# A change to a kernel

A Trainium2 kernel in raw Bass. Each change is traced through the code before it is run; then its result is given, and at the end why.

## The inputs

From the reference program:

~~~python
kernel_name = 'mk_flamingo_gated_d2_seqx_r8_c8ef26'
~~~

The reference program's inputs, by name, type and shape:

~~~text
x: float32 [64, 64, 128]
ctx_2048: float32 [64, 64, 256]
mask_BxS2_if0: int32 [64, 64]
g_xattn: float32 [2]
g_ffn: float32 [2]
L0_xattn_w_qkv: float32 [384, 128]
L0_xattn_w_proj: float32 [128, 128]
L0_xattn_b_proj: float32 [128]
L0_ffn_gate_w: float32 [128, 8]
L0_ffn_sh_gate: float32 [128, 256]
L0_ffn_sh_up: float32 [128, 256]
L0_ffn_sh_down: float32 [256, 128]
L0_ffn_rt_gate: float32 [8, 128, 256]
L0_ffn_rt_up: float32 [8, 128, 256]
L0_ffn_rt_down: float32 [8, 256, 128]
L1_xattn_W_in: float32 [128, 128]
L1_xattn_b_in: float32 [128]
L1_xattn_g_res: float32 [128]
L1_xattn_g_init: float32 [256]
L1_ffn_router_w: float32 [8, 128]
L1_ffn_router_b: float32 [8]
L1_ffn_expert_w: float32 [8, 128, 128]
L1_ffn_expert_b: float32 [8, 128]
~~~

## The kernel

This version passes the check below. Parts that the changes do not touch are left out, as marked.

~~~python
from contextlib import ExitStack
import numpy as np
import concourse.bass as bass
from concourse import mybir
F32 = mybir.dt.float32
F16 = mybir.dt.float16
BF16 = mybir.dt.bfloat16
I32 = mybir.dt.int32
U32 = mybir.dt.uint32
ALU = mybir.AluOpType
ACT = mybir.ActivationFunctionType
AX = mybir.AxisListType
ds = bass.ds
P = 128
CREDIT = 2
TURN = 4
EPS = 1e-5
class Tile:
    def __init__(self, n, turn=None, unroll=TURN):
        self.n, self.turn = n, turn
        self.t = n if turn is None else n + unroll * turn
        self.pair = n // 2 if turn is None else n // 2 + unroll // 2 * turn
        self.quad = n // 4 if turn is None else n // 4 + turn
        self.par, self.slot = n % 2, n % 4
    def cols(self, width):
        return ds(self.t * width, width)
    def done(self, per_tile=1, event=0):
        return (self.t + CREDIT) * per_tile + event + 1
    def freed(self, per_tile=1, event=0, back=None):
        back = CREDIT * per_tile if back is None else back
        return (self.t + CREDIT) * per_tile + event + 1 - back
    def quad_done(self, per_quad=1, event=0):
        return (self.quad + 1) * per_quad + event + 1
    def quad_freed(self, per_quad=1, event=0):
        return self.quad * per_quad + event + 1
def walk(eng, tiles, depth, step, before_loop=None, unroll=TURN, early=None, drain=None):
    first = -(-depth // unroll) * unroll
    assert tiles % unroll == 0 and tiles > first
    def peeled(s):
        step(lambda lag: Tile(s - lag) if 0 <= s - lag < tiles else None)
    for s in range(first):
        peeled(s)
        if early:
            early(s)
    if before_loop:
        before_loop()
    with eng.Fori(0, (tiles - first) // unroll) as turn:
        for k in range(unroll):
            step(lambda lag: Tile(first + k - lag, turn, unroll))
    for s in range(tiles, tiles + depth):
        peeled(s)
        if drain:
            drain(s - tiles)
def walk_flat(tiles, depth, step):
    for s in range(tiles + depth):
        step(lambda lag: Tile(s - lag) if 0 <= s - lag < tiles else None)
def flamingo_gated_two_layers(nc, x, ctx_k, ctx_v_swapped, consts, gates, w_qkv, w_proj, b_proj, gate_w,
                              sh_gate_up, sh_down, rt_gate_up, rt_down, patch_mask, w_in, b_in, g_res, g_init,
                              router_w, router_b, expert_w, expert_b, out):
    NT = x.shape[1] // P
    D = P
    H, HD = 16, 8
    HG, G = 4, 4
    SEQ = 64
    E = 8
    FF = 256
    PAIRS = P // SEQ
    NS = (NT * P + E * (P - 1)) // P
    NS += -NS % TURN
    CT = 4
    NC = NT // CT
    EARLY = NC // 2
    LAGS = 6
    REGION = NT * P + P
    SPARE = NS - NT
    DW = D + 1
    AHEAD = 3
    with ExitStack() as ctx:
        def sb(name, shape, dt=F32):
            return ctx.enter_context(nc.sbuf_tensor(name, shape, dt))
        def sem(name):
            return ctx.enter_context(nc.semaphore(name))
        X = sb("X", [P, NT * D])
        CK = sb("CK", [P, NT * D])
        CV = sb("CV", [P, NT * D])
        VALL = sb("VALL", [P, NT * DW])
        CW = [P, P, P, P, E, E, NS, 1, SEQ, TURN * E, HG]
        CO = [sum(CW[:i]) for i in range(len(CW))]
# ... lines 89 to 99 left out
        st = sb("st", [P, 2, 6])
        mv = sb("mv", [P, 2, 2])
        ve = sb("ve", [P, 2])
        rstd = sb("rstd", [P, 2])
        xn = sb("xn", [P, 2, D])
        xnT = sb("xnT", [P, 2, P])
        stack = sb("stack", [P, 2, 3, H, 32], F16)
        qc = sb("qc", [P, G, P], F16)
        kt = sb("kt", [P, 4, 2, G, P], F16)
        vp = sb("vp", [P, 2, 2, H, 32])
        arena = sb("arena", [P, NT * D])
        negm = sb("negm", [P, 2, HG, G], F16)
        mT = sb("mT", [H, 2, P], F16)
        qbd = arena[:, 0:4 * G * HG * P // 2].bitcast(F16).rearrange("p (s g h t) -> p s g h t", s=4, g=G, h=HG)
        pexp = sb("pexp", [P, 4, 512])
        oS = sb("oS", [P, 2, 512])
# ... lines 116 to 119 left out
        def twin(k):
            return spare[:, k * 2 * D:(k + 1) * 2 * D].rearrange("p (s d) -> p s d", s=2)
        XN2 = VALL.rearrange("p (t d) -> p t d", d=DW)
        XNT = sb("XNT", [P, NT * P])
# ... lines 124 to 132 left out
        before = sb("before", [P, 1, E], BF16)
# ... lines 134 to 160 left out
        YS = sb("YS", [P, 4, D])
        ssk = sb("ssk", [P, NT])
        ssv = sb("ssv", [P, 2, NT])
        crms = sb("crms", [P, NT])
        ginit4 = sb("ginit4", [P, CT * D])
        binB4 = sb("binB4", [P, CT * D])
        pm_i = sb("pm_i", [SEQ, SEQ], I32)
        ends16 = sb("ends16", [SEQ, 2, SEQ], BF16)
        pm = sb("pm", [SEQ, 4, SEQ])
        pcmp = kt[0:SEQ].rearrange("p s b g t -> p (s b g t)").bitcast(BF16).rearrange("p (a b) -> p a b", a=SEQ)
        winT = sb("winT", [P, D])
        gres = sb("gres", [P, 1])
        rw1 = sb("rw1", [P, 64])
        rb1 = sb("rb1", [P, E])
        w1 = sb("w1", [P, E * D])
        b1 = sb("b1", [E, D])
# ... lines 177 to 193 left out
        def shared_act(c, i):
            return pexp[:, 2 * (c % 2) + i, :] if c < EARLY else pexp[:, 2 + i, :]
        def shared_sg(c, i):
            return sg[:, i, :] if c < EARLY else late_sg[:, i, :]
        def gate_bank(c, i):
            return 2 * i if c < EARLY else 4
        def down_bank(c):
            return 4 + c % 2 if c < EARLY else 6
        pick = zeros[:, 0:2 * CT * P].rearrange("p (s t) -> p s t", s=2)
        plug = XNT[:, 0:NT * SEQ]
        DP = CV
# ... lines 205 to 210 left out
        z = vp.rearrange("p s b h c -> p s (b h c)").rearrange("p s (e t) -> p s e t", e=E)
        ROWS = E * REGION + SPARE * P
        sorted_x = nc.dram_tensor("sorted_x", (ROWS, DW), F32).ap()
        sorted_y = nc.dram_tensor("sorted_y", (NS * P, D), F32).ap()
        plugs = nc.dram_tensor("plugs", (NT * PAIRS, SEQ), F32).ap()
        PS = ctx.enter_context(nc.psum_tensor("PS", [P, 8, 512], F32))
        def hi_twice(par, w):
            at = stack[:, par, w, :, 0:16 if w == 0 else 32].rearrange("p h (c d) -> p h c d", c=2)
            return at[:, :, :, 0:8]
        def twice_over(src):
            return src.unsqueeze(2).to_broadcast([P, H, 2, HD])
        def bank16(b):
            return PS[:, b, :].bitcast(F16)
        TILE_CHUNKS = [(0, 2), (2, 8), (8, NT)]
        x_in = [sem(f"x_in{c}") for c in range(3)]
        ck_in = [sem(f"ck_in{c}") for c in range(3)]
        cv_in = [sem(f"cv_in{c}") for c in range(3)]
        consts_in = sem("consts_in")
# ... lines 229 to 236 left out
        S = {n: sem("a_" + n) for n in names.split()}
# ... lines 238 to 282 left out
        def arrived(eng, sems, tile):
            if tile is not None and tile.turn is None:
                for c, (lo, _) in enumerate(TILE_CHUNKS):
                    if tile.n == lo:
                        eng.wait_ge(sems[c], 16)
                        eng.nop(nofuse=True)
        def quad_credit(eng, *entries):
            for name, per_quad in entries:
                eng.sem_inc(S[name], per_quad)
        def credit(eng, *entries):
            for name, per_tile in entries:
                eng.sem_inc(S[name], CREDIT * per_tile)
        @block.sync
        def _(sp):
            sp.dma_start(X[:, 0:2 * D], x[:, 0:2 * D]).then_inc(x_in[0], 16)
            sp.dma_start(cst[:], consts).then_inc(consts_in, 16)
            sp.dma_start(CK[:, 0:2 * D], ctx_k[:, 0:2 * D]).then_inc(ck_in[0], 16)
            sp.dma_start(wqkv[:], w_qkv).then_inc(weights_in, 16)
            sp.dma_start(gate[:], gates).then_inc(consts_in, 16)
            sp.dma_start(pm_i[:], patch_mask).then_inc(mask_in, 16)
            sp.dma_start(wproj[:], w_proj).then_inc(weights_in, 16)
            sp.dma_start(bproj[:], b_proj).then_inc(weights_in, 16)
            sp.dma_start(gatew[:], gate_w).then_inc(weights_in, 16)
            for c in range(3):
                lo, hi = TILE_CHUNKS[c]
                if c:
                    sp.dma_start(X[:, lo * D:hi * D], x[:, lo * D:hi * D]).then_inc(x_in[c], 16)
                    sp.dma_start(CK[:, lo * D:hi * D], ctx_k[:, lo * D:hi * D]).then_inc(ck_in[c], 16)
                sp.dma_start(CV[:, lo * D:hi * D], ctx_v_swapped[:, lo * D:hi * D]).then_inc(cv_in[c], 16)
            for dst, src in ((shgu, sh_gate_up),):
                sp.dma_start(dst[:], src).then_inc(more_in, 16)
            def step(stage):
                a = stage(3)
                if a:
                    sp.wait_ge(S["max_kept"], a.done())
                    for hg in range(HG):
                        sp.dma_start(qbd[32 * hg + 24:32 * hg + 25, a.slot, :, hg, :],
                                     mT[HG * hg:HG * hg + G, a.par, :]).then_inc(shift_placed[a.par], 16)
            walk(sp, NT, LAGS, step)
            sp.wait_ge(tails_known, 1)
            for e in range(E):
                tail = sp.value_load(cnti[0:1, 0, e:e + 1], min_val=0, max_val=ROWS - P)
                sp.dma_start(sorted_x[ds(tail, P)], zeros[:, 0:DW]).then_inc(tails_zero, 16)
            sp.wait_ge(rows_known, 1)
            sp.wait_ge(spare_zero, 16)
            sp.wait_ge(tails_zero, 16 * E)
            sp.wait_ge(scattered, 16 * NT)
            def load_and_store(stage):
                l, d = stage(0), stage(7)
                if l:
                    if not (l.turn is None and l.n < 4):
                        sp.wait_ge(S["e_acted"], l.freed(back=4))
                    row = sp.value_load(rows_of[0:1, ds(l.t, 1)], min_val=0, max_val=ROWS - P)
                    sp.dma_start(xs[:, l.slot, :], sorted_x[ds(row, P)]).then_inc(xs_in[l.slot], 16)
                if d:
                    sp.wait_ge(S["e_kept"], d.done())
                    sp.dma_start(sorted_y[ds(d.t * P, P)], YS[:, d.slot, :]).then_inc(stored[d.slot], 16)
            walk(sp, NS, 7, load_and_store)
            def store_out(stage):
                o = stage(12)
                if o:
                    sp.wait_ge(S["l_out_ready"], o.done())
                    sp.dma_start(out[:, o.cols(D)], X[:, o.cols(D)]).then_inc(out_done, 16)
            walk(sp, NT, 12, store_out)
            sp.wait_ge(out_done, 16 * NT)
        @block.gpsimd
        def _(pool):
# ... lines 350 to 357 left out
            pool.memset(two_eps[:, 1:2], EPS)
            pool.memset(minus[:], -1.0)
            pool.memset(halves[:], -0.5)
            pool.memset(stack[:], 0.0)
            pool.memset(vp[:], 1.0).then_inc(pool_consts, 1)
            pool.wait_ge(pool_consts, 1)
            pool.memset(stack[:, :, 1:3, :, 24:25], 1.0)
            pool.memset(zeros[:], 0.0).then_inc(pool_consts, 1)
            pool.wait_ge(pool_consts, 2)
            late_loads = ((shd, sh_down), (rdn, rt_down), (w1, expert_w), (winT, w_in), (gres, g_res),
                          (rw1, router_w), (rb1, router_b), (b1, expert_b),
                          *((ginit4[:, q * D:q * D + D], g_init) for q in range(CT)),
                          *((binB4[:, q * D:q * D + D], b_in) for q in range(CT)), (rgu, rt_gate_up))
            def step(stage):
                l, f, a, m, c, k, e, o = (stage(i) for i in (0, 1, 4, 7, 9, 13, 14, 16))
                if m:
# ... lines 374 to 380 left out
                if a:
# ... lines 382 to 386 left out
                    for half in range(2):
# ... lines 388 to 394 left out
                        pool.tensor_copy(vp[rows, a.par, 1 - half, :, 0:HD],
                                         CV[rows, a.cols(D)].rearrange("p (h d) -> p h d", h=H))\
                            .then_inc(S["v_spread" if half else "v_half"], 1)
                    pool.wait_ge(S["v_spread"], a.done())
                if l:
                    pool.wait_ge(S["moments"], l.done())
                    pool.tensor_tensor(ve[:, l.par:l.par + 1], mv[:, l.par, 1:2], epsc[:], ALU.add)\
                        .then_inc(S["var_eps"], 1)
# ... lines 403 to 405 left out
                if f:
                    pool.wait_ge(S["normed"], f.done())
                    if f.turn is None and f.n == 0:
                        pool.wait_ge(weights_ready, 3)
# ... lines 410 to 432 left out
                if l and 2 <= l.n < 12:
                    for dst, src in late_loads[2 * l.n - 4:2 * l.n - 2]:
                        pool.dma_start(dst[:], src).then_inc(late_in, 16)
                    if l.n == 2:
                        pool.dma_start(sorted_x[E * REGION:ROWS].rearrange("(p r) d -> p (r d)", p=P), zeros[:])\
# ... lines 438 to 456 left out
            pool.wait_ge(crms_step, 2)
            pool.tensor_tensor(crms[:], crms[:], halfneg[:].to_broadcast([P, NT]), ALU.pow).then_inc(crms_step, 1)
            def gather(t):
                pool.indirect_dma_start(out=XN2[:, t, 0:D], out_offset=None, in_=sorted_y,
                                        in_offset=bass.IndirectOffsetOnAxis(ap=places[:, t:t + 1], axis=0))\
                    .then_inc(y_in[t % 4], 16)
# ... lines 463 to 506 left out
        def _(act):
# ... lines 508 to 512 left out
                   ("l_hn_ready", 1), ("l_hnT_kept", 1), ("l_normed", 1), ("l_xnT_kept", 1), ("l_mask_kept", 1))
            act.wait_ge(consts_in, 32)
            nc.scalar.activation(tgate[:], gate[:], ACT.Tanh).then_inc(gates_ready, 1)
            def ctx_hi(f):
                arrived(act, ck_in, f)
                act.wait_ge(S["ctx_turned"], f.freed())
                nc.scalar.copy(hi_twice(f.par, 2), twice_over(CK[:, f.cols(D)].rearrange("p (h d) -> p h d", h=H)))\
                    .then_inc(S["ctx_hi"], 1)
            def exp_chunk(b, j):
                act.wait_ge(S["scored_t"], b.done(4, j))
                act.wait_ge(S["averaged"], b.freed(4, j, back=4))
                nc.scalar.activation(pexp[:, j, :], PS[:, 2 + j % 2, :], ACT.Exp).then_inc(S["exped"], 1)
            def step(stage):
                l, f, s, w, b, n, c, k = (stage(i) for i in (0, 1, 2, 4, 5, 7, 9, 12))
                if n:
                    act.wait_ge(S["projected"], n.freed())
                    act.wait_ge(S["on_turned"], n.done())
                    nc.scalar.copy(onT[:, n.par, :], PS[:, 6, 0:P]).then_inc(S["on_kept"], 1)
                if s:
                    act.wait_ge(S["q_spread"], s.freed(back=1))
# ... lines 533 to 537 left out
                if f:
                    act.wait_ge(S["qkv_done"], f.freed())
                    act.wait_ge(S["xnT_done"], f.done())
                    nc.scalar.copy(xnT[:, f.par, :], PS[:, 4, 0:P]).then_inc(S["xnT_kept"], 1)
                if b:
                    exp_chunk(b, 1)
                if s:
                    act.wait_ge(S["ctx_turned"], s.done())
                    for h in range(2):
                        src = bank16(6)[:, 0:512].rearrange("p (g t) -> p g t", g=G)[:, :, 64 * h:64 * h + 64]
                        last = nc.scalar.copy(kt[:, s.slot, h, :, 64 * (1 - h):128 - 64 * h], src)
                    last.then_inc(S["ctx_kept"], 1)
                if w:
                    if not (w.turn is None and w.n < 2):
                        act.wait_ge(shift_placed[w.par], 64 * w.pair)
                    act.wait_ge(S["max_turned"], w.done())
                    nc.scalar.copy(mT[:, w.par, :], bank16(6)[0:H, 7 * P:8 * P]).then_inc(S["max_kept"], 1)
                if f:
                    act.wait_ge(S["qk_turned"], f.freed())
                    act.wait_ge(S["qkv_done"], f.done())
                    for qk in range(2):
                        src = PS[:, 4, P * (1 + qk):P * (2 + qk)].rearrange("p (h d) -> p h d", h=H)
                        last = nc.scalar.copy(hi_twice(f.par, qk), twice_over(src))
                    last.then_inc(S["hi_ready"], 1)
                    nc.scalar.copy(XN2[:, ds(f.t, 1), 0:D], PS[:, 4, 3 * P:4 * P].unsqueeze(1)).then_inc(S["v_kept"], 1)
                if b:
                    exp_chunk(b, 2)
                if c:
                    act.wait_ge(S["r_routed"], c.freed())
                    act.wait_ge(S["r_xnT_done"], c.done())
                    nc.scalar.copy(xrT[:, c.par, :], PS[:, 6, 2 * P:3 * P])
                    nc.scalar.copy(XNT[:, c.cols(P)], PS[:, 6, 2 * P:3 * P]).then_inc(S["r_xnT_kept"], 1)
                if b:
                    exp_chunk(b, 3)
# ... lines 572 to 575 left out
                if b:
                    act.wait_ge(S["o_turned"], b.freed())
                    act.wait_ge(S["averaged"], b.done(4, 3))
                    nc.scalar.copy(oS[:, b.par, :], PS[:, 7, :]).then_inc(S["o_kept"], 1)
                if k and k.slot == 3:
                    act.wait_ge(S["k_choice"], k.quad_done(5, 0))
                    act.wait_ge(S["k_score"], k.quad_freed())
                    nc.scalar.activation(faded[:], top[:], ACT.Tanh, scale=0.5).then_inc(S["k_faded"], 1)
            def shared_gate(c, i):
                act.wait_ge(S["h_lifted"], Tile(c).done(2, i))
                act.wait_ge(S["h_acted"], Tile(c).freed(2, i, back=2))
                nc.scalar.activation(shared_sg(c, i), PS[:, gate_bank(c, i), :], ACT.Silu).then_inc(S["h_gated"], 1)
            def scaled_by_gate(w, k):
                nc.scalar.activation(w, w, ACT.Copy, scale=tgate[:, k:k + 1]).then_inc(late_ready, 1)
            def gates_in_drain(k):
# ... lines 591 to 609 left out
                elif k == 11:
                    shared_gate(3, 1)
            walk(act, NT, 12, step, lambda: act.wait_ge(ck_in[2], 16), drain=gates_in_drain)
            act.wait_ge(S["h_acted"], Tile(EARLY - 1).done(2, 1))
            def sorted_step(stage):
# ... lines 615 to 620 left out
                if f:
                    act.wait_ge(S["e_lifted"], f.freed())
                    act.wait_ge(S["e_turned"], f.done())
                    nc.scalar.copy(xsT[:, f.par, :], PS[:, f.par, 0:P]).then_inc(S["e_turned_kept"], 1)
                if a:
                    act.wait_ge(S["e_down"], a.freed())
                    act.wait_ge(S["e_act_turned"], a.done())
                    nc.scalar.copy(act2T[:, a.par, :], PS[:, 4 + a.par, 0:FF]).then_inc(S["e_act_kept"], 1)
                if l and l.turn is not None and l.par == 0:
                    half = l.slot // 2
# ... lines 631 to 633 left out
            def gated_early(s):
                if s < 4:
                    scaled_by_gate(*((ginit4[:], 1), (binB4[:], 1), (w1[:, 0:512], 3), (w1[:, 512:1024], 3))[s])
            walk(act, NS, 7, sorted_step, early=gated_early)
            def patches(c):
                l = Tile(c)
                if c == 0:
                    act.wait_ge(crms_step, 3)
                    act.wait_ge(S["e_acted"], Tile(NS - 1).done())
                act.wait_ge(S["c_depooled"], l.freed())
                for q in range(CT):
                    t = CT * c + q
                    last = nc.scalar.activation(hp[:, l.par, q * D:q * D + D], CK[:, t * D:t * D + D], ACT.Copy,
                                                scale=crms[:, t:t + 1])
                last.then_inc(S["c_hp_ready"], 1)
            def filling(s):
                if s < NC:
                    patches(s)
                    shared_gate(EARLY + s // 2, s % 2)
            def last_step(stage):
# ... lines 654 to 664 left out
                if f:
                    act.wait_ge(S["l_mixed"], f.freed())
                    act.wait_ge(S["l_hnT_done"], f.done())
                    nc.scalar.copy(hnT[:, f.par, :], PS[:, 0, 0:P]).then_inc(S["l_hnT_kept"], 1)
                if b:
                    if not (b.turn is None and b.n < 2):
                        act.wait_ge(S["l_masked"], b.freed(back=4))
                    act.wait_ge(S["l_xnT_done"], b.done())
                    nc.scalar.copy(xnT4[:, b.slot, :], PS[:, 2, 0:P]).then_inc(S["l_xnT_kept"], 1)
                if m:
                    act.wait_ge(S["l_summed"], m.freed())
                    act.wait_ge(S["l_mask_turned"], m.done())
                    nc.scalar.copy(mask1T[:, m.par, :], bank16(0)[0:E, 512:512 + P]).then_inc(S["l_mask_kept"], 1)
            walk(act, NT, 12, last_step, early=filling)
        @block.vector
        def _(dve):
            credit(dve, ("stats", 1), ("moments", 1), ("normed", 1), ("lo_ready", 2), ("ctx_stacked", 1),
                   ("q_spread", 1), ("k_kept", 1), ("maxed", 4), ("recip_ready", 1),
                   ("o_normed", 1), ("x_updated", 1), ("r_stats", 1), ("r_moments", 1), ("r_normed", 1))
            quad_credit(dve, ("k_choice", 5), ("k_placed", 2))
            credit(dve, ("h_acted", 2), ("h_added", 1), ("e_acted", 1), ("e_kept", 1),
                   *((n, 1) for n in ("c_dp_kept c_picked c_put l_stats l_moments l_x3 l_stats2 l_moments2 "
                                      "l_masked l_out_ready").split()), ("l_choice", 6))
# ... lines 688 to 702 left out
            dve.wait_ge(ends_step, 3)
            dve.tensor_scalar(pm[:, 2, :], pm[:, 1, :], 0.0, float(SEQ), ALU.is_lt, ALU.mult).then_inc(ends_step, 1)
            dve.wait_ge(ends_step, 4)
            dve.tensor_tensor(ends16[:, 0, :], pm[:, 1, :], pm[:, 2, :], ALU.add).then_inc(ends_step, 1)
            dve.tensor_copy(ends16[:, 1, :], place_no[0:SEQ]).then_inc(ends_step, 1)
            no8 = exp_no8.unsqueeze(1).to_broadcast([P, TURN, E])
            logits = PS[:, 6, 3 * P:3 * P + TURN * E].rearrange("p (t e) -> p t e", e=E)
            ranks = PS[:, 6, 3 * P + TURN * E:3 * P + 2 * TURN * E].rearrange("p (t e) -> p t e", e=E)
            counts = PS[:, 6, 3 * P + 2 * TURN * E:3 * P + 2 * TURN * E + E]
            def rank_constants():
                dve.tensor_copy(upper16[:], upper)
                dve.tensor_copy(ones16[:], ones)
                dve.memset(before[:], 0.0)
                dve.tensor_scalar(edges[:], exp_no, float(REGION), float(REGION), ALU.mult, ALU.add)
                dve.tensor_copy(regions16[:], regions).then_inc(rank_consts, 1)
# ... lines 718 to 732 left out
            def place(k):
                dve.wait_ge(S["k_ranked"], k.quad_done())
                dve.tensor_tensor(mine[:], ranks, onehot[:], ALU.mult).then_inc(S["k_placed"], 1)
                dve.wait_ge(S["k_placed"], k.quad_done(2, 0))
                dve.tensor_reduce(posu[:, ds(k.quad * TURN, TURN)], mine[:], AX.X, ALU.max).then_inc(S["k_placed"], 1)
            def max_chunk(a, j):
                dve.wait_ge(S["scored"], a.done(4, j))
                dve.tensor_reduce(negm[:, a.par, :, j], PS[:, j % 2, :].rearrange("p (h k) -> p h k", h=HG),
                                  AX.X, ALU.max, negate=True).then_inc(S["maxed"], 1)
            def step(stage):
# ... lines 743 to 747 left out
                if l:
                    arrived(dve, x_in, l)
                    dve.bn_stats(st[:, l.par, :], X[:, l.cols(D)]).then_inc(S["stats"], 1)
                if m:
                    dve.wait_ge(S["bias_added"], m.done())
# ... lines 753 to 761 left out
                if m:
                    dve.wait_ge(S["x_updated"], m.done())
                    dve.nop(nofuse=True)
                    dve.bn_stats(str_[:, m.par, :], X[:, m.cols(D)]).then_inc(S["r_stats"], 1)
                if f:
                    dve.wait_ge(S["ctx_hi"], f.done())
                    dve.tensor_tensor(stack[:, f.par, 2, :, 8:16], CK[:, f.cols(D)].rearrange("p (h d) -> p h d", h=H),
                                      stack[:, f.par, 2, :, 0:8], ALU.subtract).then_inc(S["ctx_stacked"], 1)
                if m:
                    dve.wait_ge(S["r_copied"], m.freed())
                    dve.wait_ge(S["r_stats"], m.done())
                    dve.nop(nofuse=True)
                    dve.bn_aggr(mv2[:, m.par, :], str_[:, m.par, :]).then_inc(S["r_moments"], 1)
                if l:
                    dve.wait_ge(S["stats"], l.done())
                    dve.nop(nofuse=True)
                    dve.bn_aggr(mv[:, l.par, :], st[:, l.par, :]).then_inc(S["moments"], 1)
                if s:
                    dve.wait_ge(S["q_kept"], s.done())
                    for b in range(2):
                        src = bank16(5)[:, 512:1024].rearrange("p (g t) -> p g t", g=G)[:, :, 64 * b:64 * b + 64]
                        last = dve.tensor_copy(kt[:, s.slot, b, :, 64 * b:64 * b + 64], src)
                    last.then_inc(S["k_kept"], 1)
                if s:
                    for hg in range(HG):
                        last = dve.tensor_scalar(qbd[:, s.slot, :, hg, :], qc[:], in_group[:, hg:hg + 1], None, ALU.mult)
                    last.then_inc(S["q_spread"], 1)
                if a:
                    max_chunk(a, 2)
                if c:
                    dve.wait_ge(S["r_xnT_done"], c.freed())
                    dve.wait_ge(S["r_kept"], c.freed())
                    dve.wait_ge(S["r_copied"], c.done())
                    dve.tensor_scalar(xr[:, c.par, :], X[:, c.cols(D)], mvr[:, ds(c.t, 1)],
                                      rstdr[:, ds(c.t, 1)], ALU.subtract, ALU.mult).then_inc(S["r_normed"], 1)
                if f:
                    dve.wait_ge(S["v_kept"], f.done())
                    for w, col in ((0, 16), (1, 8)):
                        dve.tensor_tensor(stack[:, f.par, w, :, col:col + 8],
                                          PS[:, 4, P * (1 + w):P * (2 + w)].rearrange("p (h d) -> p h d", h=H),
                                          stack[:, f.par, w, :, 0:8], ALU.subtract).then_inc(S["lo_ready"], 1)
                if n:
                    dve.wait_ge(S["o_turned"], n.done())
                    o = PS[:, 5, :].rearrange("p (h w) -> p h w", h=H)
                    dve.reciprocal(rden[:, n.par, :], o[:, :, HD:HD + 1]).then_inc(S["recip_ready"], 1)
                    dve.wait_ge(S["recip_ready"], n.done())
                    dve.tensor_tensor(on[:, n.par, :].rearrange("p (h d) -> p h d", h=H), o[:, :, 0:HD],
                                      rden[:, n.par, :].unsqueeze(2).to_broadcast([P, H, HD]), ALU.mult)\
                        .then_inc(S["o_normed"], 1)
                if a:
                    max_chunk(a, 3)
                if l:
                    dve.wait_ge(S["xnT_done"], l.freed())
                    dve.wait_ge(S["rstd_ready"], l.done())
                    dve.tensor_scalar(xn[:, l.par, :], X[:, l.cols(D)], mv[:, l.par, 0:1],
                                      rstd[:, l.par:l.par + 1], ALU.subtract, ALU.mult).then_inc(S["normed"], 1)
            def shared_product(c, i):
                if i == 0:
                    dve.wait_ge(S["h_down"], Tile(c).freed(back=2 if c < EARLY else 1))
                dve.wait_ge(S["h_gated"], Tile(c).done(2, i))
                dve.tensor_tensor(shared_act(c, i), PS[:, gate_bank(c, i) + 1, :], shared_sg(c, i), ALU.mult)\
                    .then_inc(S["h_acted"], 1)
            def shared_add(c):
                dve.wait_ge(S["h_down"], Tile(c).done())
                xc = X[:, c * CT * D:(c + 1) * CT * D]
                dve.tensor_tensor(xc, PS[:, down_bank(c), :], xc, ALU.add).then_inc(S["h_added"], 1)
            def products_in_drain(k):
# ... lines 829 to 847 left out
                elif k == 11:
                    shared_product(3, 1)
                    shared_add(2)
            walk(dve, NT, 13, step, lambda: dve.wait_ge(x_in[2], 16), drain=products_in_drain)
            chained = [0]
            def then(ins):
                chained[0] += 1
                ins.then_inc(sort_step, 1)
                dve.wait_ge(sort_step, chained[0])
# ... lines 857 to 881 left out
            then(dve.tensor_reduce(back[:], beyond, AX.X, ALU.add))
            dve.tensor_tensor(places[:], posf[:], back[:], ALU.subtract).then_inc(places_known, 1)
            shared_add(EARLY - 1)
            def all_pairs(part):
                lo, hi = part * SEQ // 4, part * SEQ // 4 + SEQ // 4
                if not part:
                    dve.wait_ge(ends_step, 6)
                dve.tensor_tensor(pcmp[:, lo:hi], ends16[:, 1, lo:hi].unsqueeze(2).to_broadcast([SEQ, SEQ // 4, SEQ]),
                                  ends16[:, 0, :].unsqueeze(1).to_broadcast([SEQ, SEQ // 4, SEQ]), ALU.is_equal)\
                    .then_inc(ends_here, 1)
            def any_of_half(w, seen):
                dve.wait_ge(ends_here, seen)
                into = pcmp[:, :, 0:w] if w > 1 else pm[:, 1, :].unsqueeze(2)
                dve.tensor_tensor(into, pcmp[:, :, 0:w], pcmp[:, :, w:2 * w], ALU.max).then_inc(ends_here, 1)
            def boundaries():
                dve.wait_ge(ends_here, 10)
                dve.tensor_tensor_scan(pm[:, 2, :], onesf[0:SEQ, 0:SEQ], pm[:, 1, :], -1.0, ALU.mult, ALU.add)\
                    .then_inc(plug_step, 1)
                dve.wait_ge(plug_step, 1)
                dve.tensor_scalar(pm[:, 3, :], pm[:, 2, :], 0.0, float(SEQ - 1), ALU.max, ALU.min).then_inc(plug_step, 1)
            def plugs_early(s):
                if s < 4:
# ... lines 904 to 954 left out
            def depooled(c):
                f = Tile(c)
                if c == 0:
                    dve.wait_ge(late_ready, 6)
                    dve.wait_ge(S["e_act_turned"], Tile(NS - 1).done())
                dve.wait_ge(S["c_placed"], f.freed())
                dve.wait_ge(S["c_depooled"], f.done())
                dve.tensor_tensor(dp[:, f.par, :], PS[:, 7, :], ginit4[:], ALU.mult).then_inc(S["c_dp_kept"], 1)
            def put_down(c):
                dve.wait_ge(S["c_placed"], Tile(c).done())
                dve.tensor_tensor(DP[:, c * CT * D:(c + 1) * CT * D], PS[:, 3, :], binB4[:], ALU.add)\
                    .then_inc(S["c_put"], 1)
            def filling(s):
                if s < NC:
                    pick_plugs(s)
                    depooled(s)
                    if s == 0:
                        dve.wait_ge(S["e_down"], Tile(NS - 1).done())
                    shared_product(EARLY + s // 2, s % 2)
                if 1 <= s <= NC:
                    put_down(s - 1)
                    if s % 2 == 0:
                        shared_add(EARLY + s // 2 - 1)
            def last_step(stage):
                w, a, r, m, o = (stage(i) for i in (1, 6, 9, 10, 12))
                if w:
                    dve.wait_ge(S["l_x2"], w.done())
                    dve.bn_stats(st[:, w.par, :], X[:, w.cols(D)]).then_inc(S["l_stats"], 1)
                if a:
                    dve.wait_ge(S["l_added"], a.done())
                    dve.wait_ge(S["l_mixed"], a.done())
                    dve.tensor_tensor(X[:, a.cols(D)], PS[:, 1, 0:D], X[:, a.cols(D)], ALU.add).then_inc(S["l_x3"], 1)
                if w:
                    dve.wait_ge(S["l_shifts"], w.freed())
# ... lines 989 to 994 left out
                if a:
                    dve.wait_ge(S["l_x3"], a.done())
                    dve.nop(nofuse=True)
                    dve.bn_stats(str_[:, a.par, :], X[:, a.cols(D)]).then_inc(S["l_stats2"], 1)
                if r:
                    dve.wait_ge(S["l_choice"], r.done(6, 0))
# ... lines 1001 to 1036 left out
        def _(pe):
# ... lines 1038 to 1046 left out
            def scores_for_max(a, j):
                if j == 0:
                    pe.wait_ge(S["q_spread"], a.done())
                    pe.wait_ge(S["k_kept"], a.done())
                    pe.wait_ge(S["ctx_kept"], a.done())
                pe.wait_ge(S["maxed"], a.freed(4, j, back=2))
                for hg in range(HG):
                    for b in range(2):
                        last = nc.tensor.matmul(PS[64 * b:64 * b + 64, j % 2, hg * P:hg * P + P],
                                                qbd[:, a.slot, j, hg, 64 * b:64 * b + 64], kt[:, a.slot, b, j, :],
                                                start=True, stop=True)
                last.then_inc(S["scored"], 1)
            def scores_by_key(b, j):
                if j == 0:
                    pe.wait_ge(shift_placed[b.par], 64 * (b.pair + 1))
                pe.wait_ge(S["exped"], b.freed(4, j, back=2))
                seq = j // 2
                for g2 in range(2):
                    g = 2 * (j % 2) + g2
                    last = nc.tensor.matmul(PS[:, 2 + j % 2, 256 * g2:256 * g2 + 256], kt[:, b.slot, seq, g, :],
                                            qbd[:, b.slot, g, :, SEQ * seq:SEQ * seq + SEQ], start=True, stop=True)
                last.then_inc(S["scored_t"], 1)
# ... lines 1069 to 1082 left out
            def ranks(lo):
                return PS[:, 6, 3 * P + (TURN + lo) * E:3 * P + 2 * TURN * E]
            counts = PS[:, 6, 3 * P + 2 * TURN * E:3 * P + 2 * TURN * E + E]
            def shared_lift(c, i):
# ... lines 1087 to 1095 left out
                nc.tensor.matmul(PS[:, bank, :], shgu[:, i * P:i * P + P], rows, start=True, stop=True)
                nc.tensor.matmul(PS[:, bank + 1, :], shgu[:, FF + i * P:FF + i * P + P], rows, start=True, stop=True)\
                    .then_inc(S["h_lifted"], 1)
            def shared_down(c):
                if c == 0:
                    pe.wait_ge(shd_ready, 1)
                    pe.wait_ge(S["v_kept"], Tile(NT - 1).done())
                    pe.wait_ge(S["lo_ready"], Tile(NT - 1).done(2, 1))
                if c == 1:
                    pe.wait_ge(S["o_normed"], Tile(NT - 1).done())
                pe.wait_ge(S["h_acted"], Tile(c).done(2, 1))
                pe.wait_ge(S["h_added"], Tile(c).freed(back=2 if c < EARLY else 1))
                for q in range(CT):
                    for i in range(2):
# ... lines 1110 to 1113 left out
            def shared_in_drain(k):
# ... lines 1115 to 1130 left out
                elif k == 12:
                    shared_down(3)
            def turn_stack(s, w, bank, col, done):
                for g in range(G):
                    last = nc.tensor.transpose(
                        bank16(bank)[:, col + g * P:col + (g + 1) * P],
                        stack[:, s.par, w, g * HG:g * HG + HG, :].rearrange("p h c -> p (h c)"), ident16[:])
                if done:
                    last.then_inc(S[done], 1)
            def step(stage):
# ... lines 1141 to 1151 left out
                    pe.wait_ge(S["o_normed"], m.done())
                    nc.tensor.transpose(PS[:, 6, 0:P], on[:, m.par, :], identf).then_inc(S["on_turned"], 1)
                if a:
                    scores_for_max(a, 1)
                if s:
                    pe.wait_ge(S["hi_ready"], s.done())
                    pe.wait_ge(S["lo_ready"], s.done(2, 1))
                    turn_stack(s, 0, 5, 0, None)
                    turn_stack(s, 1, 5, 512, "qk_turned")
                if m:
                    pe.wait_ge(S["on_kept"], m.done())
                if rl:
                    at = 3 * P + rl.slot * E
                    nc.tensor.matmul(PS[:, 6, at:at + E], xrT[:, rl.par, :], gatew[:, 0:E], start=True, stop=True)\
                        .then_inc(S["r_routed"], 1)
# ... lines 1167 to 1189 left out
                if b:
                    scores_by_key(b, 0)
                    scores_by_key(b, 1)
                if f:
                    if s:
                        pe.wait_ge(S["v_kept"], s.done())
                        pe.wait_ge(S["lo_ready"], s.done(2, 1))
                    pe.wait_ge(S["normed"], f.done())
                    nc.tensor.transpose(PS[:, 4, 0:P], xn[:, f.par, :], identf).then_inc(S["xnT_done"], 1)
                if a:
                    scores_for_max(a, 2)
                if rl and rl.slot == 3:
                    pe.wait_ge(S["k_choice"], rl.quad_done(5, 1))
# ... lines 1203 to 1213 left out
                if s:
                    pe.wait_ge(S["ctx_stacked"], s.done())
                    turn_stack(s, 2, 6, 0, "ctx_turned")
                if b:
# ... lines 1218 to 1280 left out
            def depool(c):
                f = Tile(c)
                pe.wait_ge(S["c_dp_kept"], f.freed(back=1))
                pe.wait_ge(S["c_hp_ready"], f.done())
                nc.tensor.matmul(PS[:, 7, :], decay, hp[:, f.par, :], start=True, stop=True).then_inc(S["c_depooled"], 1)
            def place_patches(c):
                l = Tile(c)
                pe.wait_ge(S["c_put"], l.freed(back=1))
                pe.wait_ge(S["c_dp_kept"], l.done())
                pe.wait_ge(S["c_picked"], l.done())
                for q in range(CT):
                    at = slice(q * P, q * P + P)
                    last = nc.tensor.matmul(PS[:, 3, at], pick[:, l.par, at], dp[:, l.par, at], start=True, stop=True)
                last.then_inc(S["c_placed"], 1)
            def filling(s):
                if 1 <= s <= NC:
                    place_patches(s - 1)
                if s < NC:
                    depool(s)
                if s % 2 == 0 and 2 <= s <= NC:
                    shared_down(EARLY + s // 2 - 1)
                if s < NC:
                    shared_lift(EARLY + s // 2, s % 2)
                if s == NC:
                    pe.wait_ge(S["c_put"], Tile(NC - 1).done())
                    pe.wait_ge(S["h_added"], Tile(NC - 1).done())
            pe.wait_ge(bias_ready, 3)
            pe.wait_ge(late_ready, 8)
            def last_step(stage):
# ... lines 1310 to 1344 left out
                if m:
                    pe.wait_ge(*((S["l_hnT_kept"], f.done()) if f else (S["l_mask_kept"], m.freed(back=1))))
                    nc.tensor.transpose(bank16(0)[0:E, 512:512 + P], mask1[:, m.par, 1, :], ident16[:])\
                        .then_inc(S["l_mask_turned"], 1)
# ... lines 1349 to 1353 left out
def constants(ns):
# ... lines 1355 to 1360 left out
    rows = (np.arange(8), np.arange(8) - 8, np.arange(ns) * P)
    region = np.zeros((P, 32))
    region[0] = np.tile(np.arange(8) * 33 * P, 4)
# ... lines 1364 to 1366 left out
def kernel(**inputs):
# ... lines 1368 to 1373 left out
    def pad64(a):
        return _np.pad(a, ((0, 0), (0, 64 - a.shape[1])))
    def by_tile(a):
        return a.reshape(nt, 128, -1).transpose(1, 0, 2).reshape(128, -1)
# ... lines 1378 to 1404 left out
    args = [nc.dram_tensor(k, v.shape, _mybir.dt.from_np(v.dtype), kind="ExternalInput").ap() for k, v in arrays.items()]
    args.append(nc.dram_tensor("out_dram", (128, nt * 128), _mybir.dt.float32, kind="ExternalOutput").ap())
# ... lines 1407 to 1410 left out
~~~

## The check

Each version is built for the chip and then run in the instruction-level simulator with its race detector on. The run must end, and the outputs must be finite and agree with the reference within bounds. A version can fail by a data race, a semaphore race, a deadlock, NaN or inf, wrong values, a read of memory that it has not written, or a refusal by the build. The simulator fills memory that was never written with NaN and refuses most reads of bytes that still belong to an earlier tile. The race detector takes semaphore waits and drains, with what follows from them, as order. Queue order serves between TensorE's matmuls and transposes, except in the row-tile case below; on another engine it does not order a compute instruction's write after an earlier compute instruction's read, whatever the distance. It also counts as data races, when nothing orders them, two engines on one PSUM bank and 32-partition quadrant, reads included; two matmuls from different row tiles of one tiling mode into one bank and quadrant; and two Pool instructions in which different Q7 cores both read or both write the same 16 partitions, the cores being counted from each operand's start partition. A wait on an engine's compute instruction covers its earlier compute instructions. Most reads of SBUF or PSUM bytes last written under another tensor's name are refused, padding included.

## Change 1, to the kernel above

~~~diff
--- before.py
+++ after.py
@@ -103,9 +103,10 @@
         rstd = sb("rstd", [P, 2])
         xn = sb("xn", [P, 2, D])
         xnT = sb("xnT", [P, 2, P])
-        stack = sb("stack", [P, 2, 3, H, 32], F16)
+        stack = sb("stack", [P, 2, 3, H + 1, 32], F16)
         qc = sb("qc", [P, G, P], F16)
-        kt = sb("kt", [P, 4, 2, G, P], F16)
+        ktp = sb("ktp", [P, 4, 9 * P], F16)
+        kt = ktp[:, :, 0:8 * P].rearrange("p s (b g t) -> p s b g t", b=2, g=G)
         vp = sb("vp", [P, 2, 2, H, 32])
         arena = sb("arena", [P, NT * D])
         negm = sb("negm", [P, 2, HG, G], F16)
@@ -167,7 +168,7 @@
         pm_i = sb("pm_i", [SEQ, SEQ], I32)
         ends16 = sb("ends16", [SEQ, 2, SEQ], BF16)
         pm = sb("pm", [SEQ, 4, SEQ])
-        pcmp = kt[0:SEQ].rearrange("p s b g t -> p (s b g t)").bitcast(BF16).rearrange("p (a b) -> p a b", a=SEQ)
+        pcmp = ktp[0:SEQ].rearrange("p s x -> p (s x)")[:, 0:SEQ * SEQ].bitcast(BF16).rearrange("p (a b) -> p a b", a=SEQ)
         winT = sb("winT", [P, D])
         gres = sb("gres", [P, 1])
         rw1 = sb("rw1", [P, 64])
@@ -214,11 +215,22 @@
         sorted_y = nc.dram_tensor("sorted_y", (NS * P, D), F32).ap()
         plugs = nc.dram_tensor("plugs", (NT * PAIRS, SEQ), F32).ap()
         PS = ctx.enter_context(nc.psum_tensor("PS", [P, 8, 512], F32))
-        def hi_twice(par, w):
-            at = stack[:, par, w, :, 0:16 if w == 0 else 32].rearrange("p h (c d) -> p h c d", c=2)
-            return at[:, :, :, 0:8]
+        def parts(par, w, col, step, width):
+            pitch = (H + 1) * 32
+            flat = stack[:, par].rearrange("p w h c -> p (w h c)")[:, w * pitch:]
+            if w == 2:
+                return flat[:, 0:H * 32].rearrange("p (h c) -> p h c", c=32)[:, :, col:col + width]
+            rows = flat[:, col:col + 2 * (pitch + step)].rearrange("p (w x) -> p w x", w=2)
+            return rows[:, :, 0:H * 32].rearrange("p w (h c) -> p w h c", c=32)[:, :, :, 0:width]
         def twice_over(src):
             return src.unsqueeze(2).to_broadcast([P, H, 2, HD])
+        def own_half(slot):
+            return ktp[:, slot].rearrange("p (b x) -> p b x", b=2)[:, :, 0:G * P].rearrange("p b (g t) -> p b g t", g=G)[:, :, :, 0:SEQ]
+        def ctx_half(slot):
+            skewed = ktp[:, slot, SEQ:SEQ + 2 * 7 * SEQ].rearrange("p (b k t) -> p b k t", b=2, t=SEQ)
+            return skewed[:, :, 0:7:2, :]
+        def by_seq(bank):
+            return bank.rearrange("p (g b t) -> p b g t", g=G, b=2)
         def bank16(b):
             return PS[:, b, :].bitcast(F16)
         TILE_CHUNKS = [(0, 2), (2, 8), (8, NT)]
@@ -361,7 +373,7 @@
             pool.memset(stack[:], 0.0)
             pool.memset(vp[:], 1.0).then_inc(pool_consts, 1)
             pool.wait_ge(pool_consts, 1)
-            pool.memset(stack[:, :, 1:3, :, 24:25], 1.0)
+            pool.memset(stack[:, :, 1:3, 0:H, 24:25], 1.0)
             pool.memset(zeros[:], 0.0).then_inc(pool_consts, 1)
             pool.wait_ge(pool_consts, 2)
             late_loads = ((shd, sh_down), (rdn, rt_down), (w1, expert_w), (winT, w_in), (gres, g_res),
@@ -516,7 +528,8 @@
             def ctx_hi(f):
                 arrived(act, ck_in, f)
                 act.wait_ge(S["ctx_turned"], f.freed())
-                nc.scalar.copy(hi_twice(f.par, 2), twice_over(CK[:, f.cols(D)].rearrange("p (h d) -> p h d", h=H)))\
+                nc.scalar.copy(parts(f.par, 2, 8, 0, 16).rearrange("p h (c d) -> p h c d", c=2),
+                               twice_over(CK[:, f.cols(D)].rearrange("p (h d) -> p h d", h=H)))\
                     .then_inc(S["ctx_hi"], 1)
             def exp_chunk(b, j):
                 act.wait_ge(S["scored_t"], b.done(4, j))
@@ -543,9 +556,7 @@
                     exp_chunk(b, 1)
                 if s:
                     act.wait_ge(S["ctx_turned"], s.done())
-                    for h in range(2):
-                        src = bank16(6)[:, 0:512].rearrange("p (g t) -> p g t", g=G)[:, :, 64 * h:64 * h + 64]
-                        last = nc.scalar.copy(kt[:, s.slot, h, :, 64 * (1 - h):128 - 64 * h], src)
+                    last = nc.scalar.copy(ctx_half(s.slot), by_seq(bank16(6)[:, 0:512]))
                     last.then_inc(S["ctx_kept"], 1)
                 if w:
                     if not (w.turn is None and w.n < 2):
@@ -555,9 +566,9 @@
                 if f:
                     act.wait_ge(S["qk_turned"], f.freed())
                     act.wait_ge(S["qkv_done"], f.done())
-                    for qk in range(2):
-                        src = PS[:, 4, P * (1 + qk):P * (2 + qk)].rearrange("p (h d) -> p h d", h=H)
-                        last = nc.scalar.copy(hi_twice(f.par, qk), twice_over(src))
+                    hi = parts(f.par, 0, 0, 8, 16).rearrange("p w h (c d) -> p w h c d", c=2)
+                    qk = PS[:, 4, P:3 * P].rearrange("p (w h d) -> p w h d", w=2, h=H)
+                    last = nc.scalar.copy(hi, qk.unsqueeze(3).to_broadcast([P, 2, H, 2, HD]))
                     last.then_inc(S["hi_ready"], 1)
                     nc.scalar.copy(XN2[:, ds(f.t, 1), 0:D], PS[:, 4, 3 * P:4 * P].unsqueeze(1)).then_inc(S["v_kept"], 1)
                 if b:
@@ -678,7 +689,7 @@
             walk(act, NT, 12, last_step, early=filling)
         @block.vector
         def _(dve):
-            credit(dve, ("stats", 1), ("moments", 1), ("normed", 1), ("lo_ready", 2), ("ctx_stacked", 1),
+            credit(dve, ("stats", 1), ("moments", 1), ("normed", 1), ("lo_ready", 1), ("ctx_stacked", 1),
                    ("q_spread", 1), ("k_kept", 1), ("maxed", 4), ("recip_ready", 1),
                    ("o_normed", 1), ("x_updated", 1), ("r_stats", 1), ("r_moments", 1), ("r_normed", 1))
             quad_credit(dve, ("k_choice", 5), ("k_placed", 2))
@@ -765,8 +776,8 @@
                     dve.bn_stats(str_[:, m.par, :], X[:, m.cols(D)]).then_inc(S["r_stats"], 1)
                 if f:
                     dve.wait_ge(S["ctx_hi"], f.done())
-                    dve.tensor_tensor(stack[:, f.par, 2, :, 8:16], CK[:, f.cols(D)].rearrange("p (h d) -> p h d", h=H),
-                                      stack[:, f.par, 2, :, 0:8], ALU.subtract).then_inc(S["ctx_stacked"], 1)
+                    dve.tensor_tensor(parts(f.par, 2, 0, 0, 8), CK[:, f.cols(D)].rearrange("p (h d) -> p h d", h=H),
+                                      parts(f.par, 2, 8, 0, 8), ALU.subtract).then_inc(S["ctx_stacked"], 1)
                 if m:
                     dve.wait_ge(S["r_copied"], m.freed())
                     dve.wait_ge(S["r_stats"], m.done())
@@ -778,9 +789,7 @@
                     dve.bn_aggr(mv[:, l.par, :], st[:, l.par, :]).then_inc(S["moments"], 1)
                 if s:
                     dve.wait_ge(S["q_kept"], s.done())
-                    for b in range(2):
-                        src = bank16(5)[:, 512:1024].rearrange("p (g t) -> p g t", g=G)[:, :, 64 * b:64 * b + 64]
-                        last = dve.tensor_copy(kt[:, s.slot, b, :, 64 * b:64 * b + 64], src)
+                    last = dve.tensor_copy(own_half(s.slot), by_seq(bank16(5)[:, 512:1024]))
                     last.then_inc(S["k_kept"], 1)
                 if s:
                     for hg in range(HG):
@@ -796,10 +805,8 @@
                                       rstdr[:, ds(c.t, 1)], ALU.subtract, ALU.mult).then_inc(S["r_normed"], 1)
                 if f:
                     dve.wait_ge(S["v_kept"], f.done())
-                    for w, col in ((0, 16), (1, 8)):
-                        dve.tensor_tensor(stack[:, f.par, w, :, col:col + 8],
-                                          PS[:, 4, P * (1 + w):P * (2 + w)].rearrange("p (h d) -> p h d", h=H),
-                                          stack[:, f.par, w, :, 0:8], ALU.subtract).then_inc(S["lo_ready"], 1)
+                    dve.tensor_tensor(parts(f.par, 0, 16, -16, 8), PS[:, 4, P:3 * P].rearrange("p (w h d) -> p w h d", w=2, h=H),
+                                      parts(f.par, 0, 0, 8, 8), ALU.subtract).then_inc(S["lo_ready"], 1)
                 if n:
                     dve.wait_ge(S["o_turned"], n.done())
                     o = PS[:, 5, :].rearrange("p (h w) -> p h w", h=H)
@@ -1155,7 +1162,7 @@
                     scores_for_max(a, 1)
                 if s:
                     pe.wait_ge(S["hi_ready"], s.done())
-                    pe.wait_ge(S["lo_ready"], s.done(2, 1))
+                    pe.wait_ge(S["lo_ready"], s.done())
                     turn_stack(s, 0, 5, 0, None)
                     turn_stack(s, 1, 5, 512, "qk_turned")
                 if m:
@@ -1193,7 +1200,7 @@
                 if f:
                     if s:
                         pe.wait_ge(S["v_kept"], s.done())
-                        pe.wait_ge(S["lo_ready"], s.done(2, 1))
+                        pe.wait_ge(S["lo_ready"], s.done())
                     pe.wait_ge(S["normed"], f.done())
                     nc.tensor.transpose(PS[:, 4, 0:P], xn[:, f.par, :], identf).then_inc(S["xnT_done"], 1)
                 if a:
~~~

### Trace

**Step 1. The hunks.**
- `stack` grows from H to H + 1 rows per part, so a part's pitch becomes 17*32 = 544 fp16.
- `ktp` [P, 4, 1152] fp16 replaces `kt`, which becomes a view of columns 0..1023 of each slot.
- `pcmp` is now cut from `ktp[0:SEQ]`.
- `hi_twice` goes; `parts`, `own_half`, `ctx_half` and `by_seq` come.
- The Pool memset of ones is limited to rows `0:H`.
- The ScalarE `ctx_hi` copy writes columns 8..23 of part 2.
- The two `ctx_kept` copies become one, reading bank 6.
- The two `hi_ready` copies become one, reading bank 4.
- The DVE credit for `lo_ready` goes from 2 per tile to 1.
- The DVE context subtract writes columns 0..7 and reads 8..15.
- The two `k_kept` copies become one, reading bank 5.
- The two subtracts with one `lo_ready` increment each become one subtract with one increment.
- Two PE waits in `step` go from `s.done(2, 1)` to `s.done()`.

**Step 2. `parts` offsets.** The flat row of one parity has 3*544 = 1632 elements. For hi, `parts(par, 0, 0, 8, 16)` takes 0:1104, split into 2 x 552. Part 0 starts at 0 and part 1 at 552 = 544 + 8. For lo, `parts(par, 0, 16, -16, 8)` takes 16:1072, split into 2 x 528. Part 0 starts at column 16, and part 1 at 16 + 528 = 544, its column 0. The longest slice ends at 1104, below 1632, and `0:H * 32` = 512 fits in both 528 and 552.

**Step 3. Does the product still hold?** Query columns are hi, hi, lo at 0, 8, 16. Key columns are now lo, hi, hi at 0, 8, 16. The dot product is hi*lo + hi*hi + lo*hi, the same three terms as before. Context keys follow the key layout, and their subtract reads hi at 8..15. Column 24 keeps its ones, because the hi write ends at 23. Order is sound.

**Step 4. Unwritten bytes.** `pool.memset(stack[:], 0.0)` covers row H too. `turn_stack` reads rows `g * HG:g * HG + HG`, so at most 15. The padding 1024..1151 of each `ktp` slot is outside every `kt[...]` read. `own_half` reshapes all 1152 but keeps 0:512 of each 576. `pcmp` takes the first 4096 of 4608 elements per partition, and the four `all_pairs` parts write all 64 rows before the halving reads them, under the name `ktp`. No unwritten read appears.

**Step 5. `own_half` and `ctx_half` destinations.** Old own halves lie at b*512 + g*128 + 64*b, so 0 and 576 for g = 0. `own_half` has b pitch 576: 0 and 576. Old context halves lie at 64 and 512. `ctx_half` starts at 64 with pitch 7*64 = 448: 64 and 512, k stepping 2, so g*128. Addresses match, and both shapes are [P, b=2, g=4, 64].

**Step 6. Is the source walked in the same order?** `by_seq` returns `bank.rearrange("p (g b t) -> p g b t", g=G, b=2)`, shape [P, 4, 2, 64]. The destination is [P, 2, 4, 64]. Both hold 512 elements. The old loop put source columns `g*128 + 64*b` at (b, g). If the orders differed, either a builder check would refuse the shapes, or keys would land under the wrong group and sequence. Does the builder refuse? The passing code has `dve.reciprocal(rden[:, n.par, :], o[:, :, HD:HD + 1])`, a [P, 16] output from a [P, 16, 1] input, so exact shape equality is not enforced at least there. For a copy with permuted sizes the Trainium skill does not say. This is wrong values if it runs to the end, with a refusal possible.

**Step 7. Operand legality of the others.** The joined subtract has three free dimensions, 2, 16, 8, on each operand, with only one tensor input from PSUM. The joined hi copy has output dimensions 2, 16, 2, 8. Its last two merge to a run of 16, and its input's w and h merge at step 8 (16*8 = 128). Start addresses are even bytes. Writes go to SBUF, so the 4-byte PSUM write rule is not touched. Growth is 2*3*32*2 = 384 bytes for `stack` plus 4*128*2 = 1024 for `ktp`; the full total cannot be formed from the printed lines.

**Step 8. Removed increments and their waits.** Do the merged copies lose order? `ctx_kept`, `hi_ready` and `k_kept` already had one increment, on the last instruction, so their counts hold. The merged copies keep their preceding waits: `ctx_turned`, `qkv_done`/`qk_turned`, `q_kept`. The subtract still follows `v_kept`, which comes after the hi copy on ScalarE.

**Step 9. `lo_ready` by numbers.** The credit is 2*1 = 2, then +1 per tile. Tile 0: value 3, `s.done()` = (0 + 2) + 0 + 1 = 3. Tile 10: value 13, target 13. With NT = 32 (region stride 33*P = NT*P + P), tile 31: value 34, target 34. Both `step` waits agree.

**Step 10. Other waits on `lo_ready`.** `shared_down`, printed and outside every hunk, holds for c == 0:
`pe.wait_ge(S["lo_ready"], Tile(NT - 1).done(2, 1))`.
Its target is (31 + 2)*2 + 1 + 1 = 68. Before the change the count reached 4 + 64 = 68 exactly. Now it ends at 2 + 32 = 34. The only printed increment is the one subtract per tile; the passing total equals the old target exactly, leaving none for another source.

**Step 11. Is `shared_down(0)` reached?** NC = 8 and EARLY = 4. The body of `shared_in_drain` is mostly left out, but it ends with `shared_down(3)` at k == 12. DVE calls `shared_add(2)` at k == 11, which waits for `h_down` of `Tile(2)`. `filling` starts only at `EARLY`, so chunk 0's product must come from the drain. PE stops there at 34 of 68; DVE then waits on `h_down`, and ScalarE waits on `h_acted`. Nothing raises `lo_ready` after the last tile.

**Step 12. Weighing.** The PE wait in `shared_down(0)` is unreachable on every schedule and comes before any output is stored. A fault in the `by_seq` order would only show in compared outputs, which a stuck run never reaches; its rival effect is a build refusal over shapes. No new race was found in the main walk. The forecast is a hang, with refusal as the main alternative.

Verdict before the run: it deadlocks (chance of passing: 2 in 100).

### Result

The version deadlocked.

~~~text
DeadlockException: Deadlock detected!
simulate(): machine quiescent with 10 timeline(s) still parked — deadlock:
  The program has branches, so an instruction said to be still to come may never run.
  Core 0: PE is stuck at I-8771 (EventSemaphore, just before kernel.py:1117): a_lo_ready (Sem122) is 34 and must be >= 68. Everything found on this core that adds to it has run; DVE I-4723 (TensorTensor, kernel.py:808) is the last in program order.
  Core 0: PL is stuck at I-1580 (TensorScalarPtr, kernel.py:429): k_faded (Sem171) is 7 and must be >= 8. ACT I-3138 (Activation, kernel.py:594) would add 1, but comes 4 instructions after I-3133, where ACT is stuck; 1 more instruction would add to it.
  Core 0: SP is stuck at I-148 (TensorLoad, kernel.py:336): tails_known (Sem179) is 0 and must be >= 1. DVE I-4940 (TensorCopy, kernel.py:867) would add 1, but comes 21 instructions after I-4900, where DVE is stuck.
  Core 0: DVE is stuck at I-4900 (TensorTensor, kernel.py:829): h_gated (Sem186) is 7 and must be >= 8. ACT I-3141 (Activation, kernel.py:598) would add 1, but comes 6 instructions after I-3133, where ACT is stuck; 12 more instructions would add to it.
  Core 0: ACT is stuck at I-3133 (Even
~~~

## Trying a fix

Step 10 found this stall: PE at I-8771 reads a_lo_ready 34 against 68, the `Tile(NT - 1).done(2, 1)` target that `shared_down(0)` kept while the credit and subtract were halved. Both waits in `step` were already converted; this is the only printed target left.

~~~diff
--- before.py
+++ after.py
@@ -1108,5 +1108,5 @@
                     pe.wait_ge(shd_ready, 1)
                     pe.wait_ge(S["v_kept"], Tile(NT - 1).done())
-                    pe.wait_ge(S["lo_ready"], Tile(NT - 1).done(2, 1))
+                    pe.wait_ge(S["lo_ready"], Tile(NT - 1).done())
                 if c == 1:
                     pe.wait_ge(S["o_normed"], Tile(NT - 1).done())
~~~

The target becomes (31 + 2) + 0 + 1 = 34, reached only by tile 31's joined subtract, so the read of bank 4 still precedes the matmuls of `shared_down(0)`. No bytes are added. The hang stopped the run before its outputs were compared, so a value fault in the joined copies, above all in the order in which `by_seq` walks its source, remains the main risk, with a left-out `lo_ready` wait behind it. Chance of passing: 85 in 100.

The patched version passed the check.

The run confirms the patch, and shows that the version with the joined copies is built and agrees with the reference within bounds; it was not run on a chip. The patch cures the fault: the wait still covers the last tile's subtract before `shared_down(0)` goes on, and no order is added beyond that. It gives up no overlap and no part of the change. The fear of a value fault through `by_seq` did not come true within the check's bounds. That fits the print: `by_seq` has its dimensions in the order b, g and both destinations in the order b, g.

## Why change 1 failed

The rule, from the code: a wait target must count the same increments per tile as its producer, the credit included. Before the change, `("lo_ready", 2)` and two subtracts per tile matched `done(2, 1)` at every printed wait on it, and that protected `shared_down`. On a chip the stale target could never be met either, since the code holds no further increment, so the kernel would hang (not run).

The trace in hindsight. The forecast before the run was right, for the real cause: step 10 decided it, and its numbers recount.

Step 11 is false in "DVE then waits on `h_down`": DVE is stuck on `h_gated`, whose target of 8 is `Tile(1).done(2, 1)` in `shared_product`. Its "ScalarE waits on `h_acted`" does not fit the message either. ScalarE is stuck at I-3133, before the `k_faded` activation I-3138, and the next instruction to raise `h_gated` is I-3141. The `h_acted` wait in `shared_gate` stands directly before that activation, so ScalarE has not come to it; which semaphore holds it is cut off in the message. That step leaned on the left-out body of `shared_in_drain`.

Step 6 is false as a forecast of the check in "This is wrong values if it runs to the end". The patched version leaves `by_seq`, `own_half` and `ctx_half` as they were, was not refused, and agreed with the reference within bounds. Step 12 repeats the doubt, and neither effect it names appeared. By the printed shapes the two sides list their blocks in the same order, b, g. The patched version also bears out steps 4 and 7 on unwritten padding and operand legality.

To carry over. When merged instructions lower a semaphore's increments per tile, search the whole kernel for waits on that semaphore, helpers outside the main step included, and recompute each target at the last tile against credit plus increments.
